# A change to a kernel

A Trainium2 kernel in Tile for eight cores. Each change is traced through the code before it is run; then its result is given, and at the end why.

## The inputs

From the reference program:

~~~python
kernel_name = 'mk_adaln_d1_jaxref_r8_296332'
~~~

The reference program's inputs, by name, type and shape, before any split over the cores:

~~~text
L0_attn_x: bfloat16 [16, 256, 128]
L0_attn_W: bfloat16 [128, 384]
L0_attn_b: bfloat16 [384]
L0_ffn_gamma_light: bfloat16 [128]
L0_ffn_wq_light: bfloat16 [128, 512]
L0_ffn_wkv_light: bfloat16 [128, 1024]
L0_ffn_wo_light: bfloat16 [512, 128]
L0_ffn_q_routing_token: bfloat16 [128]
L0_ffn_kv_routing_token: bfloat16 [128]
L0_ffn_gamma_heavy: bfloat16 [128]
L0_ffn_wq_heavy: bfloat16 [128, 512]
L0_ffn_wkv_heavy: bfloat16 [1024, 128]
L0_ffn_wo_heavy: bfloat16 [512, 128]
L0_c: bfloat16 [16, 128]
L0_wmod: bfloat16 [128, 768]
~~~

## The kernel

This version passes the check below. Parts that the changes do not touch are left out, as marked.

~~~python
import math
import random
import numpy as np
import concourse.bass as bass
from concourse import mybir
F32 = mybir.dt.float32
BF = mybir.dt.bfloat16
ALU = mybir.AluOpType
AF = mybir.ActivationFunctionType
EN = mybir.EngineType
SH = ("core_a", "core_b", "hbm")
LN2 = math.log(2.0)
KF = 144.0
# ... lines 14 to 20 stand in the diff
    def __init__(self, buf, idx, chain=()):
        self.buf, self.idx, self.chain = buf, idx, chain
    def __getitem__(self, idx):
        return View(self.buf, self.idx, self.chain + (("__getitem__", (idx,), {}),))
# ... lines 25 to 28 left out
    def get(self):
        v = self.buf.tile[self.idx]
        for name, a, k in self.chain:
            v = getattr(v, name)(*a, **k)
        return v
    def mask(self):
        idx = self.idx if isinstance(self.idx, tuple) else (self.idx,)
        p = idx[0]
        if isinstance(p, slice) and p.start is not None and p.stop is not None and p.start % 64 == 0 and p.stop % 64 == 0:
            p = slice(p.start // 64, p.stop // 64)
        else:
            p = slice(None)
        m = np.zeros(self.buf.mshape, bool)
        m[(p,) + idx[1:]] = True
        return m.reshape(-1)
class Buf:
    def __init__(self, name, shape, dt, ring=None, tile=None, ready=0.0):
        self.name, self.shape, self.dt, self.ring, self.tile, self.ready = name, shape, dt, ring, tile, ready
        self.mshape = (2,) + tuple(shape[1:])
        self.acc = []
        self.psum = ring is not None
# ... lines 50 to 60 stand in the diff
            def __getattr__(self, meth):
                return lambda *a, **k: rec.record([(name, meth, a, k)])
        return E()
    def __enter__(self):
        self.cur = []
        return self
    def __exit__(self, *exc):
        calls, self.cur = self.cur, None
        self.add([("tensor", sum(self.cost("tensor", c) for c in calls), calls)], calls)
    def flex(self, *alts):
        self.add([(a[0], self.cost(a[0], a), [a]) for a in alts], [alts[0]])
    def record(self, call):
        if self.cur is not None:
            self.cur += call
        else:
            e = call[0][0]
            self.add([(e, self.cost(e, call[0]), call)], call)
    @staticmethod
    def views(call):
        _, meth, a, k = call
        vs = [v for v in a if isinstance(v, View)] + [v for n, v in k.items() if isinstance(v, View) and n != "out"]
        out = k.get("out")
        if out is None:
            out, vs = vs[0], vs[1:]
        return out, vs
    def cost(self, eng, call):
        out, ins = self.views(call)
        m = out.mask()
        full = m.reshape(2, -1).any(0).sum()
        n = float(full)
# ... lines 91 to 115 stand in the diff
            for v in ins:
                acc.append((v.buf, v.mask(), False))
            acc.append((out.buf, out.mask(), True))
        for buf, m, w in acc:
            op.ready = max(op.ready, buf.ready)
            if buf not in op.bufs:
                op.bufs.append(buf)
            for o, om, ow in buf.acc:
                if o is not op and (w or ow or (buf.psum and o.opts[0][0] != opts[0][0])) and (buf.psum and not (w or ow) or (m & om).any()):
                    op.deps.add(o)
        for a in acc:
            a[0].acc.append((op, a[1], a[2]))
        for d in op.deps:
            d.succ.append(op)
        self.ops.append(op)
    LAT = {"tensor": 110.0, "vector": 120.0, "scalar": 150.0, "gpsimd": 150.0}
    def levels(self):
# ... lines 133 to 141 stand in the diff
            for b in op.bufs:
                if b.ring:
                    touch[b] = touch.get(b, 0) + 1
        done = {b: 0.0 for b in touch}
        slots = {r: [None] * k for r, (_, k) in self.rings.items()}
        has = set()
        free = {"tensor": 0.0, "vector": 0.0, "scalar": 0.0, "gpsimd": 0.0}
        ready = [op for op in self.ops if not left[op]]
        start, end, eng = {}, {}, {}
# ... lines 151 to 174 stand in the diff
            order.append(op)
            for b in op.bufs:
                if b.ring:
                    if b not in has:
                        sl = slots[b.ring]
# ... lines 180 to 184 left out
            for q in op.succ:
                base[q] = max(base[q], s + c + self.LAT[e])
                left[q] -= 1
                if not left[q]:
# ... lines 189 to 202 stand in the diff
        pos = {op: i for i, op in enumerate(order)}
        last = 0.0
        for op in sorted(order, key=lambda o: (start[o], pos[o])):
            e = eng[op]
            if e == "tensor":
# ... lines 208 to 222 stand in the diff
    with tc.sbuf_pool(name="sb", bufs=1) as sb, \
            tc.psum_pool(name="psa", bufs=2) as psa, \
            tc.psum_pool(name="psm", bufs=3) as psm, \
            tc.psum_pool(name="psn", bufs=1) as psn:
        rec = Recorder(nc, {"a": (psa, 2), "m": (psm, 3)})
        V, S, G, T = nc.vector, nc.scalar, nc.gpsimd, nc.tensor
        D = nc.sync.dma_start
        uid = [0]
        def st(name, shape, dt=F32, ready=0.0):
            return Buf(name, shape, dt, tile=sb.tile(shape, dt, name=name), ready=ready)
        def ring(r, shape, dt=F32):
            uid[0] += 1
            return Buf("%s%d" % (r, uid[0]), list(shape), dt, ring=r)
        def pa(name, shape=(128, 2, 512), dt=F32):
            return ring("a", shape, dt)
        def pm(name, shape=(128, 512), dt=F32):
            return ring("m", shape, dt)
        S.preload_act_table_set("natural_log_exp_and_others")
        xb = [st("xb%d" % b, [128, 2, 128], BF, 2700.0 + 700 * b) for b in range(2)]
# ... lines 242 to 245 left out
        W = st("W", [128, 384], BF, 4900.0)
# ... lines 247 to 252 left out
        D(out=crow.tile[:], in_=ins["L0_c"][:])
        D(out=xb[0].tile[:], in_=xr[:, 0:2, :])
        D(out=xb[1].tile[:], in_=xr[:, 2:4, :])
        D(out=wmod.tile[:], in_=ins["L0_wmod"][:])
        D(out=brow.tile[:], in_=ins["L0_attn_b"][:].rearrange("(t d) -> t d", t=3))
        D(out=W.tile[:], in_=ins["L0_attn_W"][:])
        D(out=rows2.tile[0:1, :], in_=ins["L0_ffn_gamma_light"][:].unsqueeze(0))
        D(out=rows2.tile[1:2, :], in_=ins["L0_ffn_gamma_heavy"][:].unsqueeze(0))
        D(out=rows2.tile[2:3, :], in_=ins["L0_ffn_q_routing_token"][:].unsqueeze(0))
        D(out=wl.tile[:, 0:512], in_=ins["L0_ffn_wq_light"][:])
        D(out=wl.tile[:, 512:1536], in_=ins["L0_ffn_wkv_light"][:])
        D(out=wkvh.tile[:], in_=ins["L0_ffn_wkv_heavy"][:].rearrange("(h p) d -> p h d", p=128))
        D(out=wqh.tile[:], in_=ins["L0_ffn_wq_heavy"][:])
        D(out=wol.tile[:], in_=ins["L0_ffn_wo_light"][:].rearrange("(k p) d -> p k d", p=128))
        D(out=woh.tile[:], in_=ins["L0_ffn_wo_heavy"][:].rearrange("(k p) d -> p k d", p=128))
        def select(t, n, cmp, fill, cm=1, step=-1):
            G.affine_select(out=t, in_=t, compare_op=cmp, fill=fill, base=0, pattern=[[step, n]], channel_multiplier=cm)
        idb = st("idb", [128, 128], BF, 1550.0)
        G.memset(idb.tile[:], 1.0)
        select(idb.tile[:], 128, ALU.is_equal, 0.0)
        eps = st("eps", [128, 1], F32, 1400.0)
        V.memset(eps.tile[:], 1e-5)
        ones = st("ones", [128, 128], BF, 1400.0)
# ... lines 276 to 291 stand in the diff
        V.memset(vv.tile[:, :, :, :, 64:65], 1.0)
# ... lines 293 to 303 stand in the diff
        silu = st("silu", [128, 2], BF)
        mod = st("mod", [128, 6, 2])
        mod1 = st("mod1", [128, 2, 2])
        xn = st("xn", [128, 4, 128], BF)
        h1T = st("h1T", [128, 2, 256], BF)
        bvb = st("bvb", [128, 128], BF)
        gsg = st("gsg", [128, 2, 2])
        gab = st("gab", [128, 2, 2])
        gate = st("gate", [128, 2, 2])
        dg = st("dg", [128, 2, 2, 128], BF)
        Wv = st("Wv", [128, 2, 128], BF)
        gbb = st("gbb", [128, 2, 128])
        qk = st("qk", [128, 2, 2, 256], BF)
        P1 = st("P1", [128, 2, 384], BF)
        x1 = st("x1", [128, 4, 128])
        R1 = st("R1", [128, 4])
        z = st("z", [128, 4, 128])
        h2 = st("h2", [128, 512])
        sq = st("sq", [128, 512], BF)
        xh = st("xh", [128, 512], BF)
        rnb = st("rnb", [128, 512])
        wlg = st("wlg", [128, 1536], BF)
        wqg = st("wqg", [128, 512], BF)
        wh = st("wh", [128, 2, 512], BF)
        wo = st("wo", [128, 2, 2, 4, 128], BF)
# ... lines 329 to 335 stand in the diff
        S.activation(sg[:, :], cols[:, 0:2], AF.Exp, scale=-1.0)
        V.tensor_scalar(sg[:, :], sg[:, :], 1.0, None, op0=ALU.add)
        V.reciprocal(sg[:, :], sg[:, :])
        V.tensor_mul(silu[:, :], sg[:, :], cols[:, 0:2])
# ... lines 340 to 358 left out
        def norm(l, dst, src, b):
            for c in range(2):
                i = 2 * b + c
                V.tensor_scalar(dst[:, i, :], src[b][:, c, :] if l == 0 else src[:, i, :], mv[:, l, i, 0:1], rs[:, l, i:i + 1],
                                op0=ALU.subtract, op1=ALU.mult)
        def tpose(l, b):
            tp = pm("tp", [128, 256], F32 if l else BF)
            with rec:
# ... lines 367 to 411 stand in the diff
                T.matmul(o1[:, 1, :], P1[:, b, 128:256], v1[:, 2 * b, :], start=True, stop=False)
                T.matmul(o1[:, 1, :], P1[:, b, 256:384], v1[:, 2 * b + 1, :], start=False, stop=True)
            V.reciprocal(R1[:, 2 * b:2 * b + 2], o1[:, :, 128])
# ... lines 415 to 419 left out
            tp = tpose(1, b)
            sl = slice(b * 256, (b + 1) * 256)
            S.activation(sq[:, sl], tp[:, :], AF.Square, scale=mod1[:, 1, b:b + 1], bias=mod[:, 3, b:b + 1])
            V.tensor_scalar(h2[:, sl], tp[:, :], mod1[:, 1, b:b + 1], mod[:, 3, b:b + 1], op0=ALU.mult, op1=ALU.add)
            ssb = pm("ssb", [128, 256])
            T.matmul(ssb[:, :], ones[:, :], sq[:, sl], start=True, stop=True)
# ... lines 426 to 431 stand in the diff
        rT3 = pm("rT3", [128, 4], BF)
        T.transpose(rT3[:, 0:3], rows2[:, :], idb[0:3, 0:3])
        V.tensor_copy(cols[:, 5:8], rT3[:, 0:3])
# ... lines 435 to 437 left out
        for i in range(2):
            kvp = pa("kvp", [128, 4, 128], BF)
            with rec:
                for h in range(4):
                    T.transpose(kvp[:, h, :], wkvh[:, 4 * i + h, :], idb[:, :])
            S.activation(wh[:, :, i * 256:(i + 1) * 256].rearrange("p kv (h d) -> p kv h d", h=4),
                         kvp[:, :, :].rearrange("p h (kv d) -> p kv h d", kv=2), AF.Copy, scale=cols[:, 6:7])
# ... lines 445 to 524 stand in the diff
        kT = st("kT", [128, 2, 4, 512], BF)
        qT = st("qT", [128, 2, 4, 512], BF)
        acc = st("acc", [128, 4, 128])
        res = st("res", [128, 4, 128], BF)
        PL = st("PL", [128, 4, 2, 4, 128], BF)
        PH = st("PH", [128, 2, 2, 8, 256], BF)
        RR = st("RR", [128, 2, 4, 2, 4])
        on = st("on", [128, 2, 4, 2, 4, 64], BF)
        oT = st("oT", [128, 2, 4, 4, 128], BF)
        def wcol(w, lo, n):
            buf, o = w
# ... lines 536 to 553 stand in the diff
                for n in range(2):
                    T.matmul(p[:, n, :], xh[:, (c + n) * 128:(c + n + 1) * 128], wcol(WV[i], 0, 512), start=True, stop=True)
            evac(vv[:, i, c:c + 2, :, 0:64], p[:, :, :].rearrange("p n (h d) -> p n h d", h=8))
        def light_scores(w):
            sc = pa("sc")
            tk = slice(w * 128, (w + 1) * 128)
            with rec:
                for j in range(4):
                    for hf in range(2):
                        ps = slice(hf * 64, hf * 64 + 64)
                        T.matmul(sc[:, hf, j * 128:(j + 1) * 128], kT[ps, 0, j, tk], qT[ps, 0, j, tk], start=True, stop=True)
            S.activation(PL[:, w].rearrange("p a b c -> p a (b c)"), sc[:, :, :], AF.Exp, scale=0.125)
        def heavy_scores(b, jp, kc):
            qs = slice(b * 256, (b + 1) * 256)
            tk = slice(b * 256 + kc * 128, b * 256 + kc * 128 + 128)
            sc = pa("sc")
            with rec:
                for jj in range(2):
                    j = 2 * jp + jj
                    for hf in range(2):
                        ps = slice(hf * 64, hf * 64 + 64)
                        T.matmul(sc[:, hf, jj * 256:(jj + 1) * 256], kT[ps, 1, j, tk], qT[ps, 1, j, qs], start=True, stop=True)
            S.activation(PH[:, b, kc, 4 * jp:4 * jp + 4, :].rearrange("p (jj hf) q -> p hf jj q", hf=2),
                         sc[:, :, :].rearrange("p hf (jj q) -> p hf jj q", jj=2), AF.Exp, scale=0.125)
# ... lines 578 to 586 left out
        def out_chunk(i, c):
# ... lines 588 to 594 left out
            with rec:
                for k in range(4):
                    T.matmul(y[:, :], oT[:, i, c, k, :], wo[:, i, b, k, :], start=k == 0, stop=k == 3)
            if i == 0:
# ... lines 599 to 604 stand in the diff
            out_chunk(0, w)
        def heavy_av(c):
            b, qh = c // 2, c % 2
# ... lines 608 to 651 stand in the diff
~~~

## The check

Each version is built for the chip and then run in the instruction-level simulator with its race detector on. The run must end, and the outputs must be finite and agree with the reference within bounds. A version can fail by a data race, a semaphore race, a deadlock, NaN or inf, wrong values, a read of memory that it has not written, or a refusal by the build. The simulator fills memory that was never written with NaN and refuses most reads of bytes that still belong to an earlier tile. Tile gives a tile its slot at its first write; tiles of one tag take their slots in the order in which the code first writes them, while other ready work may be reordered; a deadlock over slots is found when the kernel is built. The race detector takes semaphore waits and drains, with what follows from them, as order. Queue order serves between TensorE's matmuls and transposes, except in the row-tile case below; on another engine it does not order a compute instruction's write after an earlier compute instruction's read, whatever the distance. It also counts as data races, when nothing orders them, two engines on one PSUM bank and 32-partition quadrant, reads included; two matmuls from different row tiles of one tiling mode into one bank and quadrant; and two Pool instructions in which different Q7 cores both read or both write the same 16 partitions, the cores being counted from each operand's start partition. A wait on an engine's compute instruction covers its earlier compute instructions. Most reads of SBUF or PSUM bytes last written under another tensor's name are refused, padding included.

## Change 1, to the kernel above

~~~diff
--- before.py
+++ after.py
@@ -14,7 +14,8 @@
 NT = 50
 SOLVES = 6
 OFF, CLAMP = 40.0, 87.0
-TRIES = [(w, 0, 0.0) for w in (0.0, 0.02, 0.05, 0.1, 0.2, 0.4, 0.8)]
+FILL = 0.75
+TRIES = [(w, b, win, s, n) for w in (1.0, 2.0) for b in (0.0, 1000.0) for win in (10.0, 50.0) for s, n in ((0, 0.0), (1, 1000.0), (2, 1000.0), (3, 3000.0), (4, 3000.0))]
 def input_shard_spec():
     return {"L0_attn_x": (SH, None, None), "L0_c": (SH, None)}
 class View:
@@ -50,11 +51,11 @@
     def __getitem__(self, idx):
         return View(self, idx)
 class Op:
-    __slots__ = ("n", "opts", "calls", "deps", "succ", "bufs", "ready", "bl", "start", "end", "eng")
+    __slots__ = ("n", "opts", "calls", "deps", "succ", "bufs", "ready", "bl", "part")
 class Recorder:
     def __init__(self, nc, rings):
         self.nc, self.rings = nc, rings
-        self.ops, self.cur = [], None
+        self.ops, self.cur, self.part, self.last, self.direct = [], None, 1, [], False
     def engine(self, name):
         rec = self
         class E:
@@ -91,25 +92,41 @@
         aps = sum(v.idx != slice(None) and v.buf.shape != out.buf.shape and not v.chain and v.mask().reshape(2, -1).any(0).sum() == 1 for v in ins)
         if eng == "tensor":
             f32 = ins[0].buf.dt == F32 or ins[1].buf.dt == F32
-            return max(60.0, (2.2 if f32 else 0.55) * n)
+            half = 0.5 if ins[0].mask().reshape(2, -1).any(1).sum() == 1 and ins[0].buf.shape[0] == 128 else 1.0
+            return max(264.0 if f32 else 40.0, (2.1 if f32 else 0.52) * n * half)
         if eng == "scalar":
             return 60 + 0.833 * n + 93 * aps
         if eng == "vector":
+            if call[1] == "tensor_tensor_scan":
+                return 190.0
             if call[1] == "bn_stats":
                 return 202.0
-            half = any(v.buf.psum and v.buf.dt == BF for v in ins) and aps == 0
-            return 66 + (0.52 if half else 1.04) * n + 60 * aps
+            ps = [v.buf.dt for v in ins if v.buf.psum]
+            fast = BF in ps or not ps and out.buf.dt == BF and all(v.buf.dt == BF for v in ins if v.mask().reshape(2, -1).any(0).sum() > 1)
+            return 66 + (0.52 if fast else 1.04) * n + (60 if ps else 28) * aps
         if call[1] == "affine_select":
             return 240.0
         if call[1] == "tensor_copy":
-            return 60 + 0.96 * n
-        if call[1] == "tensor_mul":
-            return 2.2 * n
-        return 60 + n if call[3].get("op0") == ALU.mult else 5.4 * n
+            return 123 + 0.84 * n
+        if call[1] in ("tensor_mul", "tensor_sub"):
+            return 137 + 1.9 * n
+        return 232 + 0.84 * n if call[3].get("op0") == ALU.mult else 5.4 * n
+    def do(self, bufs, calls):
+        for b in bufs:
+            if b.ring and b.tile is None:
+                pool, _ = self.rings[b.ring]
+                b.tile = pool.tile(list(b.shape), b.dt, name=b.name, tag=b.ring)
+        for en, meth, a, k in calls:
+            f = getattr(getattr(self.nc, en), meth)
+            f(*[v.get() if isinstance(v, View) else v for v in a],
+              **{n: v.get() if isinstance(v, View) else v for n, v in k.items()})
     def add(self, opts, calls):
+        if self.direct:
+            self.do([v.buf for c in calls for v in c[2] + tuple(c[3].values()) if isinstance(v, View)], opts[0][2])
+            return
         op = Op()
         op.n, op.opts, op.calls, op.deps, op.succ, op.bufs = len(self.ops), opts, calls, set(), [], []
-        op.ready = 0.0
+        op.ready, op.part = 0.0, self.part
         acc = []
         for c in calls:
             out, ins = self.views(c)
@@ -133,9 +150,11 @@
         for op in reversed(self.ops):
             c, e = op.opts[0][1], op.opts[0][0]
             op.bl = c + max((self.LAT[e] + s.bl for s in op.succ), default=0.0)
-    def simulate(self, w, seed, noise):
+    def simulate(self, w, boost, win, seed, noise):
         rnd = random.Random(seed)
-        pr = {op: op.bl * w + rnd.random() * noise for op in self.ops}
+        pr = {op: op.bl * w - op.n * 10.0 + rnd.random() * noise + (0.0 if op.part else boost) for op in self.ops}
+        return self.run(pr, win)
+    def run(self, pr, win):
         left = {op: len(op.deps) for op in self.ops}
         touch = {}
         for op in self.ops:
@@ -151,24 +170,21 @@
         base = {op: op.ready for op in self.ops}
         order = []
         while ready:
-            best = None
+            avail = {r: min(0.0 if o is None else (done[o] + 100.0 if touch[o] == 0 else 1e9) for o in sl) for r, sl in slots.items()}
+            cand = []
             for op in ready:
                 t = base[op]
                 for b in op.bufs:
                     if b.ring and b not in has:
-                        t = max(t, min(0.0 if o is None else (done[o] + 100.0 if touch[o] == 0 else 1e9) for o in slots[b.ring]))
+                        t = max(t, avail[b.ring])
                 if t >= 1e9:
                     continue
-                for e, c, _ in op.opts:
-                    s = max(t, free[e])
-                    key = s + (c if len(op.opts) > 1 else op.opts[0][1]) * 0.0 - pr[op]
-                    if len(op.opts) > 1:
-                        key += 0.001 * (s + c)
-                    if best is None or key < best[0]:
-                        best = (key, op, e, s, c)
-            if best is None:
+                e, c, _ = min(op.opts, key=lambda o: max(t, free[o[0]]) + o[1])
+                cand.append((max(t, free[e]), op, e, c))
+            if not cand:
                 return None
-            _, op, e, s, c = best
+            lim = min(x[0] for x in cand) + win
+            s, op, e, c = max((x for x in cand if x[0] <= lim), key=lambda x: pr[x[1]])
             ready.remove(op)
             start[op], end[op], eng[op] = s, s + c, e
             free[e] = s + c
@@ -189,14 +205,17 @@
                     ready.append(q)
         if len(order) < len(self.ops):
             return None
-        return max(end.values()), order, start, end, eng
+        t = 0.0
+        for f in sorted(end[o] for o in self.last):
+            t = max(t, f + 3400.0) + 1456.0
+        return t, order, start, end, eng
     def best(self, tries):
         self.levels()
         r = None
-        for w, seed, noise in tries:
-            q = self.simulate(w, seed, noise)
+        for t in tries:
+            q = self.simulate(*t)
             if q and (r is None or q[0] < r[0]):
-                r = q + ((w, seed, noise),)
+                r = q + (t,)
         return r
     def issue(self, plan, filler=None):
         _, order, start, end, eng, _ = plan
@@ -208,15 +227,7 @@
                 if filler:
                     filler(last, start[op])
                 last = end[op]
-            for b in op.bufs:
-                if b.ring and b.tile is None:
-                    pool, _ = self.rings[b.ring]
-                    b.tile = pool.tile(list(b.shape), b.dt, name=b.name, tag=b.ring)
-            calls = next(c for x, _, c in op.opts if x == e)
-            for en, meth, a, k in calls:
-                f = getattr(getattr(self.nc, en), meth)
-                f(*[v.get() if isinstance(v, View) else v for v in a],
-                  **{n: v.get() if isinstance(v, View) else v for n, v in k.items()})
+            self.do(op.bufs, next(c for x, _, c in op.opts if x == e))
 def kernel(tc, ins, outs):
     nc = tc.nc
     out = outs[0]
@@ -276,16 +287,14 @@
         V.memset(ones.tile[:], 1.0)
         mneg = st("mneg", [128, 3, 128], BF, 2000.0)
         V.memset(mneg.tile[:], 0.0)
-        select(mneg.tile[:, 0, :], 128, ALU.is_ge, -30000.0, cm=-1, step=1)
-        select(mneg.tile[:, 2, :], 128, ALU.is_ge, -30000.0, cm=-1, step=1)
+        select(mneg.tile[:, 0, :], 128, ALU.is_ge, -1e30, cm=-1, step=1)
+        select(mneg.tile[:, 2, :], 128, ALU.is_ge, -1e30, cm=-1, step=1)
         idf = st("idf", [128, 128], F32, 2300.0)
         G.tensor_copy(idf.tile[:], idb.tile[:])
         rbias = st("rbias", [128, 1], F32, 1400.0)
         V.memset(rbias.tile[:], 0.5 * math.log(128.0) + 15 * LN2)
         v1 = st("v1", [128, 4, 129], BF, 1400.0)
         V.memset(v1.tile[:, :, 128:129], 1.0)
-        kinv = st("kinv", [128, 128], F32, 1400.0)
-        V.memset(kinv.tile[:], 1.0 / KF)
         tri = st("tri", [128, 128], BF, 1400.0)
         V.memset(tri.tile[:], 1.0)
         vv = st("vv", [128, 2, 4, 8, 65], BF, 1400.0)
@@ -293,11 +302,6 @@
         U0 = (256.0 / KF) * math.exp(OFF)
         xt = st("xt", [128, 2, NT], F32, 1400.0)
         V.memset(xt.tile[:], U0)
-        mt = st("mt", [128, 2, 2, NT], F32, 1400.0)
-        V.memset(mt.tile[:, 0], U0 * KF / 128.0)
-        V.memset(mt.tile[:, 1], 0.0)
-        sat = st("sat", [128, 2, 2, NT], BF, 1400.0)
-        V.memset(sat.tile[:], 0.0)
         V, S, G, T = (rec.engine(n) for n in ("vector", "scalar", "gpsimd", "tensor"))
         cols = st("cols", [128, 8])
         sg = st("sg", [128, 2])
@@ -329,7 +333,7 @@
         bst = st("bst", [128, 2, 4, 6])
         mv = st("mv", [128, 2, 4, 2])
         rs = st("rs", [128, 2, 4])
-        nb = Buf("nb", [128, 512], F32, tile=psn.tile([128, 512], F32, name="nb", tag="n"))
+        warm = psn.tile([128, 512], F32, name="warm", tag="n")
         rT = pm("rT", [128, 8], BF)
         T.transpose(rT[:, 0:2], crow[:, :], idb[0:2, 0:2])
         V.tensor_copy(cols[:, 0:2], rT[:, 0:2])
@@ -367,45 +371,39 @@
                 for c in range(2):
                     T.transpose(tp[:, c * 128:(c + 1) * 128], (z if l else xn)[:, 2 * b + c, :], (idf if l else idb)[:, :])
             return tp
+        nmr = st("nmr", [128, 2])
         for b in range(2):
+            rec.part = b
             bn(0, xb, b)
-            norm(0, xn, xb, b)
+            if b == 0:
+                norm(0, xn, xb, b)
+            else:
+                V.scalar_tensor_tensor(nmr[:, :], mv[:, 0, 2:4, 0], -1.0, rs[:, 0, 2:4], op0=ALU.mult, op1=ALU.mult)
+                for c in range(2):
+                    a = (xn[:, 2 + c, :], xb[1][:, c, :], rs[:, 0, 2 + c:3 + c], nmr[:, c:c + 1]), dict(op0=ALU.mult, op1=ALU.add)
+                    rec.flex(("vector", "tensor_scalar") + a, ("gpsimd", "tensor_scalar") + a)
         for b in range(2):
+            rec.part = b
             tp = tpose(0, b)
             if b == 0:
                 V.tensor_scalar(h1T[:, b, :], tp[:, :], mod1[:, 0, b:b + 1], mod[:, 0, b:b + 1], op0=ALU.mult, op1=ALU.add)
             else:
                 S.activation(h1T[:, b, :], tp[:, :], AF.Identity, scale=mod1[:, 0, b:b + 1], bias=mod[:, 0, b:b + 1])
+        rec.part = 0
         rT2 = pm("rT2", [128, 4], BF)
         T.transpose(rT2[:, 0:3], brow[:, :], idb[0:3, 0:3])
         V.tensor_copy(cols[:, 2:5], rT2[:, 0:3])
-        V.tensor_copy(bvb[:, :], cols[:, 4:5].broadcast_to([128, 128]))
-        for b in range(2):
-            V.tensor_scalar(dg[:, 0, b, :], idb[:, :], gate[:, 0, b:b + 1], None, op0=ALU.mult)
-            G.tensor_scalar(dg[:, 1, b, :], idb[:, :], gate[:, 1, b:b + 1], 1.0, op0=ALU.mult, op1=ALU.mult)
+        a = (bvb[:, :], cols[:, 4:5].broadcast_to([128, 128])), {}
+        rec.flex(("vector", "tensor_copy") + a, ("gpsimd", "tensor_copy") + a)
+        for i in range(2):
+            for b in range(2):
+                a = (dg[:, i, b, :], idb[:, :], gate[:, i, b:b + 1], 1.0), dict(op0=ALU.mult, op1=ALU.mult)
+                rec.flex(("vector", "tensor_scalar") + a, ("gpsimd", "tensor_scalar") + a)
         gps = pm("gps", [128, 256])
         T.matmul(gps[:, :], ones[:, :], dg[:, 0].rearrange("p b d -> p (b d)"), start=True, stop=True)
         for b in range(2):
             V.tensor_mul(Wv[:, b, :], gps[:, b * 128:(b + 1) * 128], W[:, 256:384])
-        for b in range(2):
-            pq = pm("pq", [128, 256]), pm("pk", [128, 256])
-            for i in range(2):
-                T.matmul(pq[i][:, :], W[:, i * 128:(i + 1) * 128], h1T[:, b, :], start=True, stop=True)
-            V.tensor_scalar(qk[:, b, 1, :], pq[1][:, :], cols[:, 3:4], None, op0=ALU.add)
-            S.activation(qk[:, b, 0, :], pq[0][:, :], AF.Identity, bias=cols[:, 2:3])
-            sc = pa("sc1", [128, 384])
-            with rec:
-                T.matmul(sc[:, :], idb[:, :], mneg[:, :, :].rearrange("p a b -> p (a b)"), start=True, stop=False)
-                T.matmul(sc[:, 0:256], qk[:, b, 1, 0:128], qk[:, b, 0, :], start=False, stop=False)
-                T.matmul(sc[:, 256:384], qk[:, b, 1, 128:256], qk[:, b, 0, 128:256], start=False, stop=True)
-            S.activation(P1[:, b, :], sc[:, :], AF.Exp, scale=128 ** -0.5)
-            pv = pm("pv", [128, 2, 128])
-            with rec:
-                for c in range(2):
-                    T.matmul(pv[:, c, :], bvb[:, :], dg[:, 0, b, :], start=True, stop=False)
-                    T.matmul(pv[:, c, :], h1T[:, b, c * 128:(c + 1) * 128], Wv[:, b, :], start=False, stop=True)
-            rec.flex(("vector", "tensor_copy", (v1[:, 2 * b:2 * b + 2, 0:128], pv[:, :, :]), {}),
-                     ("scalar", "copy", (v1[:, 2 * b:2 * b + 2, 0:128], pv[:, :, :]), {}))
+        def after_scores(b):
             o1 = pa("o1", [128, 2, 129])
             with rec:
                 T.matmul(o1[:, 0, :], P1[:, b, 0:128], v1[:, 2 * b, :], start=True, stop=True)
@@ -426,6 +424,28 @@
             S.activation(rnb[:, sl], ssb[:, :], AF.Ln, scale=float(2 ** 30))
             S.activation(rnb[:, sl], rnb[:, sl], AF.Exp, scale=-0.5, bias=rbias[:, :])
             V.scalar_tensor_tensor(xh[:, sl], rnb[:, sl], 1e12 * math.sqrt(128.0), h2[:, sl], op0=ALU.min, op1=ALU.mult)
+        for b in range(2):
+            rec.part = b
+            pq = pm("pq", [128, 256]), pm("pk", [128, 256])
+            for i in range(2):
+                T.matmul(pq[i][:, :], W[:, i * 128:(i + 1) * 128], h1T[:, b, :], start=True, stop=True)
+            V.tensor_scalar(qk[:, b, 1, :], pq[1][:, :], cols[:, 3:4], None, op0=ALU.add)
+            S.activation(qk[:, b, 0, :], pq[0][:, :], AF.Identity, bias=cols[:, 2:3])
+            sc = pa("sc1", [128, 384])
+            with rec:
+                T.matmul(sc[:, :], idb[:, :], mneg[:, :, :].rearrange("p a b -> p (a b)"), start=True, stop=False)
+                T.matmul(sc[:, 0:256], qk[:, b, 1, 0:128], qk[:, b, 0, :], start=False, stop=False)
+                T.matmul(sc[:, 256:384], qk[:, b, 1, 128:256], qk[:, b, 0, 128:256], start=False, stop=True)
+            S.activation(P1[:, b, :], sc[:, :], AF.Exp, scale=128 ** -0.5)
+            pv = pm("pv", [128, 2, 128])
+            with rec:
+                for c in range(2):
+                    T.matmul(pv[:, c, :], bvb[:, :], dg[:, 0, b, :], start=True, stop=False)
+                    T.matmul(pv[:, c, :], h1T[:, b, c * 128:(c + 1) * 128], Wv[:, b, :], start=False, stop=True)
+            rec.flex(("vector", "tensor_copy", (v1[:, 2 * b:2 * b + 2, 0:128], pv[:, :, :]), {}),
+                     ("scalar", "copy", (v1[:, 2 * b:2 * b + 2, 0:128], pv[:, :, :]), {}))
+            after_scores(b)
+        rec.part = 1
         gps1 = pm("gps1", [128, 256])
         T.matmul(gps1[:, :], ones[:, :], dg[:, 1].rearrange("p b d -> p (b d)"), start=True, stop=True)
         S.copy(gbb[:, :, :], gps1[:, :].rearrange("p (b d) -> p b d", b=2))
@@ -445,80 +465,113 @@
         for i, w in enumerate((wol, woh)):
             for b in range(2):
                 G.tensor_mul(wo[:, i, b], w[:, :, :], gbb[:, b, :].unsqueeze(1).broadcast_to([128, 4, 128]))
+        M1 = NT - 1
+        NG = 384
+        good = st("good", [128, NG], BF, 1400.0)
+        nc.vector.memset(good.tile[:], 1.0)
+        def between(lo, hi, v, a, b):
+            n = v.mask().reshape(2, -1).any(0).sum()
+            for o, x, op in ((lo, a, ALU.is_ge), (hi, b, ALU.is_le)):
+                G.tensor_scalar(good[:, o:o + n], v, x, 1.0, op0=op, op1=ALU.mult)
+        between(0, 4, R1[:, 0:4], 1e-30, 1e25)
         scol = st("scol", [128, 4])
         E4 = st("E4", [128, 2, 2])
-        scp = nb[:, 200:204]
-        with rec:
-            for c in range(4):
-                T.matmul(nb[:, 200 + c:201 + c], h2[:, c * 128:(c + 1) * 128], cols[:, 7:8], start=True, stop=True)
-        V.tensor_scalar(E4[:, :, :].rearrange("p a b -> p (a b)"), scp, OFF, CLAMP, op0=ALU.add, op1=ALU.min)
-        S.activation(E4[:, :, :], E4[:, :, :], AF.Exp)
-        V.tensor_copy(scol[:, :], scp)
-        M1 = NT - 1
-        at = st("at", [128, 2, NT])
-        def nw(i):
-            return nb[:, i * 2 * NT:(i + 1) * 2 * NT]
-        for _ in range(SOLVES):
-            V.tensor_tensor(sat[:, :, :, 1:NT], E4[:, :, :].rearrange("p b h -> p h b").unsqueeze(3).broadcast_to([128, 2, 2, M1]),
-                            xt[:, :, 0:M1].unsqueeze(1).broadcast_to([128, 2, 2, M1]), op=ALU.is_ge)
+        Es = st("Es", [128, 2, 2, 2], BF)
+        at = st("at", [128, 2, M1])
+        below = st("below", [128, 2, 2, M1], BF)
+        def scores(b):
+            scp = pm("scp", [128, 2])
             with rec:
                 for h in range(2):
-                    T.matmul(nw(0), ones[:, :], sat[:, h].rearrange("p b n -> p (b n)"), start=h == 0, stop=h == 1)
-            for h in range(2):
-                for b in range(2):
-                    V.tensor_scalar(mt[:, h, b, 1:NT], xt[:, b, 0:M1], E4[:, b, h:h + 1], E4[:, b, h:h + 1], op0=ALU.is_gt, op1=ALU.mult)
-            with rec:
-                for h in range(2):
-                    T.matmul(nw(1), kinv[:, :], mt[:, h].rearrange("p b n -> p (b n)"), start=h == 0, stop=h == 1)
-            V.tensor_scalar(at[:, :, :].rearrange("p b n -> p (b n)"), nw(0), 1.0 / KF, None, op0=ALU.mult)
-            V.tensor_tensor_scan(xt[:, :, :].rearrange("p b n -> p (b n)"), at[:, :, :].rearrange("p b n -> p (b n)"),
-                                 nw(1), 0.0, op0=ALU.mult, op1=ALU.add)
-        srp = pm("srp")
+                    c = 2 * b + h
+                    T.matmul(scp[:, h:h + 1], h2[:, c * 128:(c + 1) * 128], cols[:, 7:8], start=True, stop=True)
+            V.tensor_copy(scol[:, 2 * b:2 * b + 2], scp[:, :])
+            return scp
+        above = st("above", [128, 2, 2, M1], BF)
+        def newton(b):
+            scp = scores(b)
+            V.tensor_scalar(E4[:, b, :], scp[:, :], OFF, CLAMP, op0=ALU.add, op1=ALU.min)
+            S.activation(E4[:, b, :], E4[:, b, :], AF.Exp)
+            V.tensor_scalar(Es[:, 0, b, :], E4[:, b, :], 1.0 / KF, None, op0=ALU.mult)
+            V.scalar_tensor_tensor(Es[:, 1, b, :], E4[:, b, :], 1.0 / KF, Es[:, 0, b, :], op0=ALU.mult, op1=ALU.subtract)
+            xbc = xt[:, b, 0:M1].unsqueeze(1).broadcast_to([128, 2, M1])
+            ebc = E4[:, b, :].unsqueeze(2).broadcast_to([128, 2, M1])
+            for _ in range(SOLVES):
+                V.tensor_tensor(below[:, b], xbc, ebc, op=ALU.is_gt)
+                nw = pm("nw", [128, 2, M1])
+                with rec:
+                    for h in range(2):
+                        T.matmul(nw[:, 0, :], ones[:, :], below[:, b, h, :], start=h == 0, stop=h == 1)
+                    for h in range(2):
+                        for i in range(2):
+                            T.matmul(nw[:, 1, :], Es[:, i, b, h:h + 1].broadcast_to([128, 128]), below[:, b, h, :],
+                                     start=h + i == 0, stop=h + i == 2)
+                V.tensor_scalar(at[:, b, :], nw[:, 0, :], -1.0 / KF, 256.0 / KF, op0=ALU.mult, op1=ALU.add)
+                V.tensor_tensor_scan(xt[:, b, 1:NT], at[:, b, :], nw[:, 1, :], U0, op0=ALU.mult, op1=ALU.add)
+            V.tensor_tensor(above[:, b], xbc, ebc, op=ALU.is_gt)
+        for b in range(2):
+            rec.part = b
+            newton(b)
+        ab = above[:, :, :, :].rearrange("p b h n -> p (b h n)")
+        G.tensor_sub(ab, ab, below[:, :, :, :].rearrange("p b h n -> p (b h n)"))
+        G.tensor_mul(ab, ab, ab)
+        G.tensor_scalar(good[:, 136:332], ab, -1.0, 1.0, op0=ALU.mult, op1=ALU.add)
         scb = st("scb", [128, 4, 128])
-        G.tensor_copy(scb[:, :, :], scol[:, :].unsqueeze(2).broadcast_to([128, 4, 128]))
-        with rec:
-            for c in range(4):
-                T.transpose(srp[:, c * 128:(c + 1) * 128], scb[:, c, :], idf[:, :])
         srow = st("srow", [128, 512])
-        rec.flex(("scalar", "copy", (srow[:, :], srp[:, :]), {}), ("vector", "tensor_copy", (srow[:, :], srp[:, :]), {}))
+        def score_rows():
+            srp = pm("srp")
+            G.tensor_copy(scb[:, :, :], scol[:, :].unsqueeze(2).broadcast_to([128, 4, 128]))
+            with rec:
+                for c in range(4):
+                    T.transpose(srp[:, c * 128:(c + 1) * 128], scb[:, c, :], idf[:, :])
+            rec.flex(("scalar", "copy", (srow[:, :], srp[:, :]), {}), ("vector", "tensor_copy", (srow[:, :], srp[:, :]), {}))
         gt = st("gt", [128, 4, 256], BF)
         eq = st("eq", [128, 4, 128], BF)
-        for c in range(4):
-            b, hh = c // 2, c % 2
-            base = b * 256
-            sc = scol[:, c:c + 1]
-            dgr = srow[:, base + hh * 128: base + hh * 128 + 128]
-            ot = srow[:, base + (1 - hh) * 128: base + (1 - hh) * 128 + 128]
-            G.tensor_scalar(gt[:, c, (1 - hh) * 128:(1 - hh) * 128 + 128], ot, sc, 1.0,
-                            op0=ALU.is_le if hh == 0 else ALU.is_lt, op1=ALU.mult)
-            G.tensor_scalar(gt[:, c, hh * 128:hh * 128 + 128], dgr, sc, 1.0, op0=ALU.is_lt, op1=ALU.mult)
-            G.tensor_scalar(eq[:, c, :], dgr, sc, 1.0, op0=ALU.is_equal, op1=ALU.mult)
-            G.affine_select(out=eq[:, c, :], in_=eq[:, c, :], compare_op=ALU.is_gt, fill=0.0, base=0,
-                            pattern=[[1, 128]], channel_multiplier=-1)
+        sel = st("sel", [128, 2, 2])
+        def ranks():
+            for c in range(4):
+                b, hh = c // 2, c % 2
+                base = b * 256
+                sc = scol[:, c:c + 1]
+                dgr = srow[:, base + hh * 128: base + hh * 128 + 128]
+                ot = srow[:, base + (1 - hh) * 128: base + (1 - hh) * 128 + 128]
+                G.tensor_scalar(gt[:, c, (1 - hh) * 128:(1 - hh) * 128 + 128], ot, sc, 1.0,
+                                op0=ALU.is_le if hh == 0 else ALU.is_lt, op1=ALU.mult)
+                G.tensor_scalar(gt[:, c, hh * 128:hh * 128 + 128], dgr, sc, 1.0, op0=ALU.is_lt, op1=ALU.mult)
+                G.tensor_scalar(eq[:, c, :], dgr, sc, 1.0, op0=ALU.is_equal, op1=ALU.mult)
+                G.affine_select(out=eq[:, c, :], in_=eq[:, c, :], compare_op=ALU.is_gt, fill=0.0, base=0,
+                                pattern=[[1, 128]], channel_multiplier=-1)
+            rk = pm("rk", [128, 4])
+            with rec:
+                for b in range(2):
+                    for ih in range(2):
+                        c = 2 * b + ih
+                        o = rk[:, c:c + 1]
+                        for jh in range(2):
+                            T.matmul(o, gt[:, 2 * b + jh, ih * 128:(ih + 1) * 128], ones[:, 0:1], start=jh == 0, stop=False)
+                        T.matmul(o, eq[:, c, :], ones[:, 0:1], start=False, stop=True)
+            V.tensor_scalar(sel[:, :, :].rearrange("p a b -> p (a b)"), rk[:, :], 127.5, None, op0=ALU.is_lt)
+        score_rows()
+        ranks()
         G.affine_select(out=tri[:, :], in_=tri[:, :], compare_op=ALU.is_ge, fill=0.0, base=0, pattern=[[1, 128]], channel_multiplier=-1)
-        sel = st("sel", [128, 2, 2])
-        with rec:
-            for b in range(2):
-                for ih in range(2):
-                    c = 2 * b + ih
-                    o = nb[:, 204 + c:205 + c]
-                    for jh in range(2):
-                        T.matmul(o, gt[:, 2 * b + jh, ih * 128:(ih + 1) * 128], ones[:, 0:1], start=jh == 0, stop=False)
-                    T.matmul(o, eq[:, c, :], ones[:, 0:1], start=False, stop=True)
-        V.tensor_scalar(sel[:, :, :].rearrange("p a b -> p (a b)"), nb[:, 204:208], 127.5, None, op0=ALU.is_lt)
+        pr = pm("pr", [128, 6])
         sat4 = st("sat4", [128, 2, 2], BF)
         V.tensor_tensor(sat4[:, :, :], E4[:, :, :], xt[:, :, M1:NT].broadcast_to([128, 2, 2]), op=ALU.is_ge)
         with rec:
-            T.matmul(nb[:, 208:210], tri[:, :], sat4[:, :, 0], start=True, stop=True)
-            T.matmul(nb[:, 210:212], tri[:, :], sat4[:, :, 1], start=True, stop=False)
-            T.matmul(nb[:, 210:212], ones[:, :], sat4[:, :, 0], start=False, stop=True)
-            T.matmul(nb[:, 212:214], ones[:, :], sat4[:, :, 0], start=True, stop=False)
-            T.matmul(nb[:, 212:214], ones[:, :], sat4[:, :, 1], start=False, stop=True)
+            T.matmul(pr[:, 0:2], tri[:, :], sat4[:, :, 0], start=True, stop=True)
+            T.matmul(pr[:, 2:4], tri[:, :], sat4[:, :, 1], start=True, stop=False)
+            T.matmul(pr[:, 2:4], ones[:, :], sat4[:, :, 0], start=False, stop=True)
+            T.matmul(pr[:, 4:6], ones[:, :], sat4[:, :, 0], start=True, stop=False)
+            T.matmul(pr[:, 4:6], ones[:, :], sat4[:, :, 1], start=False, stop=True)
         asel = st("asel", [128, 2, 2])
-        V.scalar_tensor_tensor(asel[:, :, :], nb[:, 208:212].rearrange("p (h b) -> p b h", h=2), 128.5, sat4[:, :, :], op0=ALU.is_lt, op1=ALU.mult)
+        V.scalar_tensor_tensor(asel[:, :, :], pr[:, 0:4].rearrange("p (h b) -> p b h", h=2), 128.5, sat4[:, :, :], op0=ALU.is_lt, op1=ALU.mult)
         many = st("many", [128, 2, 2], mybir.dt.uint8)
-        V.tensor_scalar(many[:, :, :], nb[:, 212:214].unsqueeze(2).broadcast_to([128, 2, 2]), 127.5, None, op0=ALU.is_gt)
+        V.tensor_scalar(many[:, :, :], pr[:, 4:6].unsqueeze(2).broadcast_to([128, 2, 2]), 127.5, None, op0=ALU.is_gt)
         V.copy_predicated(sel[:, :, :], many[:, :, :], asel[:, :, :])
+        fine = st("fine", [128, 2, 2])
+        V.scalar_tensor_tensor(fine[:, :, :], xt[:, :, M1:NT].broadcast_to([128, 2, 2]), 1e-30, E4[:, :, :], op0=ALU.mult, op1=ALU.is_le)
+        V.scalar_tensor_tensor(good[:, 332:336].rearrange("p (a b) -> p a b", a=2), sel[:, :, :], 0.5, fine[:, :, :], op0=ALU.is_lt, op1=ALU.max)
+        V.tensor_scalar(good[:, 336:338], xt[:, :, M1], 1e-25, None, op0=ALU.is_ge)
         WQ = ((wlg, 0), (wqg, 0))
         WK = ((wlg, 512), (wh, 0))
         WV = ((wlg, 1024), (wh, 1))
@@ -536,18 +589,13 @@
             return buf[:, o, lo:lo + n] if buf is wh else buf[:, o + lo:o + lo + n]
         def evac(dst, src):
             rec.flex(("scalar", "copy", (dst, src), {}), ("vector", "tensor_copy", (dst, src), {}))
-        def proj(dst, w, i, j):
-            for b in range(2):
-                p = pm("pp", [128, 256])
-                sl = slice(b * 256, (b + 1) * 256)
-                T.matmul(p[:, :], wcol(w[i], j * 128, 128), xh[:, sl], start=True, stop=True)
-                evac(dst[:, i, j, sl], p[:, :])
-        def proj2(dst, w, i, j):
-            p = pa("pp")
-            with rec:
-                for n in range(2):
-                    T.matmul(p[:, n, :], wcol(w[i], (j + n) * 128, 128), xh[:, :], start=True, stop=True)
-            evac(dst[:, i, j:j + 2, :], p[:, :, :])
+        def proj(dst, w, i, b):
+            p = pa("pp", [128, 4, 256])
+            sl = slice(b * 256, (b + 1) * 256)
+            with rec:
+                for j in range(4):
+                    T.matmul(p[:, j, :], wcol(w[i], j * 128, 128), xh[:, sl], start=True, stop=True)
+            evac(dst[:, i, :, sl], p[:, :, :])
         def projv2(i, c):
             p = pa("pp")
             with rec:
@@ -599,6 +647,7 @@
                 V.tensor_add(acc[:, c, :], y[:, :], x1[:, c, :])
             else:
                 V.scalar_tensor_tensor(res[:, c, :], y[:, :], sel[:, b, c % 2:c % 2 + 1], acc[:, c, :], op0=ALU.mult, op1=ALU.add)
+                rec.last.append(rec.ops[-1])
         def light_av(w):
             for g in range(2):
                 av_group(0, w, g, lambda h: [(PL[:, w, h % 2, h // 2, :], vv[:, 0, w, h, :])])
@@ -608,44 +657,148 @@
             for g in range(2):
                 av_group(1, c, g, lambda h: [(PH[:, b, kc, h, qh * 128:(qh + 1) * 128], vv[:, 1, 2 * b + kc, h, :]) for kc in range(2)])
             out_chunk(1, c)
-        for j in (0, 2):
-            proj2(kT, WK, 0, j)
-            proj2(qT, WQ, 0, j)
-        light_scores(0)
-        light_scores(1)
-        projv2(0, 0)
-        light_scores(2)
-        light_scores(3)
-        light_av(0)
-        light_av(1)
-        projv2(0, 2)
-        proj2(kT, WK, 1, 0)
-        proj2(qT, WQ, 1, 0)
-        light_av(2)
-        light_av(3)
-        heavy_scores(0, 0, 0)
-        heavy_scores(0, 0, 1)
-        projv2(1, 0)
-        proj2(kT, WK, 1, 2)
-        proj2(qT, WQ, 1, 2)
-        heavy_scores(0, 1, 0)
-        heavy_scores(0, 1, 1)
-        heavy_av(0)
-        heavy_av(1)
-        projv2(1, 2)
-        for jp in range(2):
-            for kc in range(2):
-                heavy_scores(1, jp, kc)
-        heavy_av(2)
-        heavy_av(3)
+        def feed_forward(light_scores, heavy_scores):
+            for b in range(2):
+                rec.part = b
+                proj(kT, WK, 0, b)
+                proj(qT, WQ, 0, b)
+                light_scores(2 * b)
+                light_scores(2 * b + 1)
+                projv2(0, 2 * b)
+                proj(kT, WK, 1, b)
+                proj(qT, WQ, 1, b)
+                light_av(2 * b)
+                light_av(2 * b + 1)
+                projv2(1, 2 * b)
+                for jp in range(2):
+                    for kc in range(2):
+                        heavy_scores(b, jp, kc)
+                heavy_av(2 * b)
+                heavy_av(2 * b + 1)
+                if not rec.direct:
+                    between(8 + 16 * b, 72 + 16 * b, RR[:, 0, 2 * b:2 * b + 2].rearrange("p c g h -> p (c g h)"), 1e-30, 1e25)
+                    between(40 + 16 * b, 104 + 16 * b, RR[:, 1, 2 * b:2 * b + 2].rearrange("p c g h -> p (c g h)"), 1e-30, 1e25)
+        feed_forward(light_scores, heavy_scores)
+        bad = st("bad", [1, 4])
+        tot = st("tot", [1, 1])
+        junk = st("junk", [1, 64])
+        cnt = pm("cnt", [1, 64])
+        with rec:
+            for i in range(NG // 64):
+                T.matmul(cnt[:, :], ones[:, 0:1], good[:, i * 64:(i + 1) * 64], start=i == 0, stop=i == NG // 64 - 1)
+        V.tensor_scalar(junk[:, :], cnt[:, :], 1.0, 0.0, op0=ALU.mult, op1=ALU.add, accum_out=tot[:, :])
+        V.tensor_scalar(bad[:, :], tot[:, :].broadcast_to([1, 4]), 128.0 * NG - 0.5, None, op0=ALU.is_lt)
+        def filler(a, b):
+            for _ in range(int((b - max(a, 300.0)) * (0.97 / 107.0 if a < 5000.0 else FILL / 66.0))):
+                nc.tensor.matmul(warm[:, 0:128], ones.tile[:], ones.tile[:], start=True, stop=True)
         plan = rec.best(TRIES)
         with tc.manual_schedule(engines={EN.PE, EN.DVE, EN.Activation, EN.Pool}):
-            rec.issue(plan)
+            rec.issue(plan, filler)
         every = sb.tile([128, 8, 4, 128], BF, name="every")
+        bads = sb.tile([1, 8, 4], F32, name="bads")
         orr = out[:].flatten_outer_dims().rearrange("(r c p) d -> p c r d", r=8, p=128)
-        with tc.collective(replica_groups=[list(range(8))], shared_outs=[every[:]], sems=4) as cc:
-            for c in range(4):
+        seq = [c for _, c in sorted((plan[3][rec.last[c]], c) for c in range(4))]
+        GROUPS = [list(range(8))]
+        with tc.collective(replica_groups=GROUPS, shared_outs=[every[:], bads[:]], sems=5) as cc:
+            for n, c in enumerate(seq):
+                if n == 3:
+                    cc.remote_dma_broadcast_einops(bads[:], bad.tile[:], remote_sem=cc.sems[4], repeat="R p f -> S p R f")
                 cc.remote_dma_broadcast_einops(every[:, :, c, :], res.tile[:, c, :], remote_sem=cc.sems[c], repeat="R p f -> S p R f")
-            for c in range(4):
+            for n, c in enumerate(seq):
+                if n == 3:
+                    cc.wait_inc(cc.sems[4], 16, acquire=[bads[:]])
                 cc.wait_inc(cc.sems[c], 16, acquire=[every[:, :, c, :]])
                 D(out=orr[:, c], in_=every[:, :, c, :])
+        worst = sb.tile([1, 1], F32, name="worst")
+        again = sb.tile([1, 1], mybir.dt.int32, name="again")
+        nc.vector.tensor_reduce(out=worst[:], in_=bads[:].rearrange("p r f -> p (r f)"), op=ALU.max, axis=mybir.AxisListType.X)
+        nc.vector.tensor_copy(again[:], worst[:])
+        rv = nc.values_load(again[0:1, 0:1], min_val=0, max_val=1)
+        rec.direct = True
+        PS = st("PS", [128, 4, 256], BF)
+        SM = st("SM", [128, 4])
+        L1 = st("L1", [128, 256])
+        Pq = st("Pq", [128, 256], BF)
+        a2 = st("a2", [128, 2])
+        lse = st("lse", [128, 2])
+        ww = st("ww", [128, 2, 256])
+        tt = st("tt", [128, 2, 256])
+        jk = st("jk", [128, 256])
+        X = mybir.AxisListType.X
+        def safe_attn1(b):
+            G.memset(P1[:, b, :], 0.0)
+            for qc in range(2):
+                n = (qc + 1) * 128
+                sc = pa("sc1", [128, 256])
+                T.matmul(sc[:, 0:n], qk[:, b, 0, qc * 128:(qc + 1) * 128], qk[:, b, 1, 0:n], start=True, stop=True)
+                V.tensor_scalar(L1[:, 0:n], sc[:, 0:n], 128 ** -0.5, None, op0=ALU.mult)
+                G.affine_select(out=L1[:, n - 128:n], in_=L1[:, n - 128:n], compare_op=ALU.is_ge, fill=-9e15, base=0,
+                                pattern=[[-1, 128]], channel_multiplier=1)
+                V.tensor_reduce(out=SM[:, 0:1], in_=L1[:, 0:n], op=ALU.max, axis=X)
+                V.tensor_scalar(SM[:, 1:2], SM[:, 0:1], -1.0, None, op0=ALU.mult)
+                S.activation(Pq[:, 0:n], L1[:, 0:n], AF.Exp, bias=SM[:, 1:2])
+                tp = pm("tps", [128, 256], BF)
+                for k in range(qc + 1):
+                    T.transpose(tp[:, k * 128:(k + 1) * 128], Pq[:, k * 128:(k + 1) * 128], idb[:, :])
+                V.tensor_copy(P1[:, b, qc * 128:qc * 128 + n], tp[:, 0:n])
+        def safe_router():
+            for b in range(2):
+                scores(b)
+            score_rows()
+            sv = srow[:, :].rearrange("p (b n) -> p b n", b=2)
+            V.tensor_copy(ww[:, :, :], sv)
+            for i in range(NT):
+                V.tensor_tensor(tt[:, :, :], sv, ww[:, :, :], op=ALU.subtract)
+                V.tensor_reduce(out=lse[:, :], in_=tt[:, :, :], op=ALU.max, axis=X)
+                V.tensor_scalar(SM[:, 0:2], lse[:, :], -1.0, None, op0=ALU.mult)
+                for b in range(2):
+                    S.activation(jk[:, :], tt[:, b, :], AF.Exp, bias=SM[:, b:b + 1], accum_out=a2[:, b:b + 1])
+                S.activation(a2[:, :], a2[:, :], AF.Ln)
+                V.scalar_tensor_tensor(a2[:, :], a2[:, :], -1.0, lse[:, :], op0=ALU.mult, op1=ALU.subtract)
+                V.tensor_scalar(a2[:, :], a2[:, :], math.log(KF), None, op0=ALU.add)
+                for b in range(2):
+                    V.tensor_scalar(ww[:, b, :], sv[:, b, :], a2[:, b:b + 1], 0.0, op0=ALU.add, op1=ALU.max)
+            for b in range(2):
+                for v, n in ((srow[:, b * 256:(b + 1) * 256], 256), (scol[:, 2 * b:2 * b + 2], 2)):
+                    V.tensor_scalar(v, v, a2[:, b:b + 1], 0.0, op0=ALU.add, op1=ALU.min)
+            S.activation(srow[:, :], srow[:, :], AF.Exp)
+            S.activation(scol[:, :], scol[:, :], AF.Exp)
+            ranks()
+        def safe_probs(sc, nh, n, put):
+            V.tensor_reduce(out=SM[:, 0:nh], in_=sc[:, :, :], op=ALU.max, axis=X)
+            V.tensor_scalar(SM[:, 0:nh], SM[:, 0:nh], -0.125, None, op0=ALU.mult)
+            for h in range(nh):
+                S.activation(PS[:, h, 0:n], sc[:, h, :], AF.Exp, scale=0.125, bias=SM[:, h:h + 1])
+                for k in range(n // 128):
+                    tp = pm("tps", [128, 128], BF)
+                    T.transpose(tp[:, :], PS[:, h, k * 128:(k + 1) * 128], idb[:, :])
+                    V.tensor_copy(put(h, k), tp[:, :])
+        def safe_light(w):
+            tk = slice(w * 128, (w + 1) * 128)
+            for hf in range(2):
+                ps = slice(hf * 64, hf * 64 + 64)
+                sc = pa("sc", [128, 4, 128])
+                for j in range(4):
+                    T.matmul(sc[:, j, :], qT[ps, 0, j, tk], kT[ps, 0, j, tk], start=True, stop=True)
+                safe_probs(sc, 4, 128, lambda h, k: PL[:, w, hf, h, :])
+        def safe_heavy(b, jp, kc):
+            tk = slice(b * 256 + kc * 128, b * 256 + kc * 128 + 128)
+            ks = slice(b * 256, (b + 1) * 256)
+            for hf in range(2):
+                ps = slice(hf * 64, hf * 64 + 64)
+                sc = pa("sc", [128, 2, 256])
+                for jj in range(2):
+                    T.matmul(sc[:, jj, :], qT[ps, 1, 2 * jp + jj, tk], kT[ps, 1, 2 * jp + jj, ks], start=True, stop=True)
+                safe_probs(sc, 2, 256, lambda h, k: PH[:, b, k, 4 * jp + 2 * h + hf, kc * 128:(kc + 1) * 128])
+        with tc.If(rv > 0):
+            for b in range(2):
+                safe_attn1(b)
+                after_scores(b)
+            safe_router()
+            feed_forward(safe_light, safe_heavy)
+            with tc.collective(replica_groups=GROUPS, shared_outs=[every[:]], sems=1) as cc:
+                cc.remote_dma_broadcast_einops(every[:].rearrange("p r c d -> p r (c d)"), res.tile[:].rearrange("p c d -> p (c d)"),
+                                               remote_sem=cc.sems[0], repeat="R p f -> S p R f")
+                cc.wait_inc(cc.sems[0], 16, acquire=[every[:]])
+                for c in range(4):
+                    D(out=orr[:, c], in_=every[:, :, c, :])
~~~

### Trace

1. Hunks in order.
 - `TRIES` becomes 5-tuples and `FILL` is added.
 - `Op.__slots__` loses `start`, `end`, `eng` and gains `part`. `Recorder` gains `part`, `last`, `direct`.
 - The cost formulas change; `do` is added; `add` gets a direct branch.
 - `simulate`/`run` choose among candidates inside a window; the plan's time comes from `self.last`.
 - `mneg` fill becomes -1e30; `kinv`, `mt`, `sat` go; `nb` (tag n) becomes `warm`.
 - Block 1's norm goes partly to Pool; `bvb` and `dg` become flexible; `after_scores` becomes a function.
 - The router is rewritten per block: `scp`, `nw`, `rk`, `pr`, `srp` on ring m; new `good`, `Es`, `below`, `above`, `fine`.
 - `proj` takes [128, 4, 256] on ring a; `feed_forward` is a function.
 - `cnt`, `junk`, `tot`, `bad` summarise `good`; `filler` is passed; `bads` is broadcast on `cc.sems[4]`.
 - `rv` guards an `If` with a safe recomputation.

2. Scheduler plumbing. `for w in ... for b in ... for win in ... for s, n` gives `(w, b, win, s, n)`, matching `simulate(self, w, boost, win, seed, noise)`. `run` returns `t, order, start, end, eng`; `best` adds `(t,)`, six fields, matching `_, order, start, end, eng, _ = plan`. `plan[3]` is `end`, so `plan[3][rec.last[c]]` sorts chunks by end time. Are the dropped slots still used? The printed code uses the dicts `start[op]`, `eng[op]`. Closed.

3. PSUM space. Ring a: [128, 2, 512] fp32 is 4096 bytes per partition, two banks; two slots make four. `proj`'s [128, 4, 256] fp32 is also 4096 bytes. Ring m: three banks; `warm`: one. Total 8. Each `p[:, j, :]` is 1024 bytes, so j = 0, 1 lie in bank 0 and j = 2, 3 in bank 1; no matmul crosses a bank.

4. Accumulation groups in `nw`. Row 0: h=0 starts, h=1 stops. Row 1 in order (h,i) = (0,0) start, (0,1), (1,0), (1,1) stop, since `h + i == 2` holds only at the last. Row 1's start clears the bits of the whole bank, as the Trainium skill's PSUM page states, but row 0 has finished by then and its data stays. The same holds in `pr`: each pair of columns completes before the next start. `rk` columns too.

5. Newton values. `below` is x > E, so the count of E >= x is 256 minus `nw[:, 0]`, and `at = (256 - nw[:, 0])/KF`. `nw[:, 1]` is the sum of E/KF where x > E, carried as a bf16 high and low part. The scan starts from U0, the value of `xt[:, b, 0]`, and writes 1..49. This matches the removed recurrence up to about 2^-17 relative. E is at most exp(87), about 6e37; divided by 144 and summed over 256 stays near 1.1e38, finite.

6. `mneg` at -1e30: identity times it adds zeros and -1e30, and `AF.Exp` with scale 128**-0.5 gives 0. Finite.

7. `good` columns: R1 0:8; RR 8:40 and 40:72 for i=0 and i=1 low bounds, 72:104 and 104:136 for the high ones (b adds 16, each view 2·2·4 = 16). 136:332 is 196 = 4·49. 332:336, 336:338. The rest stays 1 from `nc.vector.memset(good.tile[:], 1.0)`. `NG // 64` is 6, so `cnt` sums all 384 columns. No overlap and no hole.

8. The last two Vector instructions before the plan. Writer: `V.tensor_scalar(junk[:, :], cnt[:, :], ..., accum_out=tot[:, :])`. Reader: `V.tensor_scalar(bad[:, :], tot[:, :].broadcast_to([1, 4]), ...)`. Does the recorder see the first as a write of `tot`? `views` collects `[v for n, v in k.items() if isinstance(v, View) and n != "out"]`, and takes one output: `out, vs = vs[0], vs[1:]`. For the writer the list is `junk`, `cnt`, `tot`; `out` is `junk`, and `ins` is `cnt`, `tot`.

9. Then in `add`, `for v in ins: acc.append((v.buf, v.mask(), False))` records `tot` as read, and only `junk` gets `True`. For the reader, `tot` is again `False` and `bad` is `True`. The dependency test needs `(w or ow or (buf.psum and ...))`. For `tot`: w False, ow False, and `tot` comes from `st`, so `ring` is None and `psum` False. No edge. For `bad` there is no earlier access. So the `bad` operation has an empty `deps`.

10. Could creation order still put it last? `ready = [op for op in self.ops if not left[op]]` contains it from the start. `op.ready` is the maximum of `tot.ready` and `bad.ready`, both the default 0.0. In `run`, t = base = 0.0 with no ring buffer, so its start is `max(0.0, free["vector"])` = 0.0 on the first trip. `lim = min(...) + win` is 10 or 50. Candidates that read preset tiles begin at 1400 or later (`tri` 1400, `xb` 2700 and 3400, `W` 4900). `crow`'s ready time is left out; an operation on it is a TensorE transpose and would not occupy Vector anyway.

11. Priority: `op.bl * w - op.n * 10.0` is low for `bad`, whose n is near the end. That matters only among candidates within `lim`. While Vector is idle at time 0, `bad` keeps the minimum start, so it is taken as soon as nothing else starts within 10 or 50 ns. No noise value (at most 3000) changes the filter on start time. A middle trip would only matter if Vector had never been idle; it waits for the first input, so the case does not arise. The writer, which depends on `cnt` and through `good` on every `RR`, starts at the end of the plan.

12. `issue` walks `sorted(order, key=lambda o: (start[o], pos[o]))`. So the `bad` instruction is issued first, reading `tot.tile` when nothing has written it: `st("tot", [1, 1])` has no memset, and the only writer is the accumulator output issued later. `tc.manual_schedule` names EN.DVE among its engines, so the order in which `issue` walks the operations is the issued order; semaphores generated from accesses cannot make a later write serve an earlier read.

13. Is another write of `tot` hidden? The memsets on lines 293 to 303 are printed in the diff; the unprinted lines run before `tot` is created or concern other buffers, and the name `tot` first appears in this change. Nothing else covers it.

14. The remaining `accum_out`, in `safe_router`, runs with `rec.direct = True`, so `do` issues in code order and Tile sees the real access. That one closes. The `bads` exchange uses its own semaphore index 4 with `sems=5`, and waits before the fourth chunk; each core sends once. Closed.

15. Weighing. The missing edge on `tot` is met on every try, at the first Vector instruction of the plan: a read of memory never written. The later consequence, a meaningless `bad` and so a meaningless `rv`, comes after that. No other fault was found. Forecast: the check stops on a read of an unwritten tile.

Verdict before the run: it reads memory that it has not written, or goes out of bounds (chance of passing: 6 in 100).

### Result

The version read memory that it had not written, or went out of bounds.

~~~text
concourse.bass_interp.WorkerFailure: Worker process crashed during simulation: 1 (exit code 1), 3 (exit code 1), 4 (exit code 1), 5 (exit code 1), 6 (exit code 1), 7 (exit code 1), 8 (exit code 1)
Worker 1 raised RuntimeError: Attempt to read data for sbuf tensor tot_220 (id: 85) accessed memory that's uninitialized
(The other workers' errors are in this exception's `raised`, and on stderr.)
~~~

## Trying a fix

Steps 8 to 12 name this fault. The tot_220 of worker 1's message is the `tot` tile that `bad` reads before the `accum_out=tot[:, :]` instruction is issued. The repair must record `accum_out` as a write in `add`, so that every recorded reader gets its edge.

~~~diff
--- before.py
+++ after.py
@@ -134,4 +134,7 @@
                 acc.append((v.buf, v.mask(), False))
             acc.append((out.buf, out.mask(), True))
+            if isinstance(c[3].get("accum_out"), View):
+                v = c[3]["accum_out"]
+                acc.append((v.buf, v.mask(), True))
         for buf, m, w in acc:
             op.ready = max(op.ready, buf.ready)
~~~

The `junk` operation now writes `tot`, so `bad` depends on it and starts after `cnt` and every flag in `good`. No tile, semaphore or PSUM bank is added. The extra edge changes priorities slightly, and the plan may change with them. The main risk is a fault behind the early read: the flag exchange, the `If` or the rewritten router ran to no result before. Their traced arithmetic holds, so passing is likelier than not. Chance of passing: 77 in 100.

The patched version passed the check.

The run confirms that the missing write was the fault and that nothing else stops the check; the version was not run on a chip. The patch cures it: `bad` now waits for its real producer. It takes back no part of the change. `accum_out` still counts as an input as well, which adds no edge here, only a term in the estimated cost. The pass does not show that the body of `tc.If(rv > 0)` was executed.

## Why change 1 failed

The rule comes from the recorder's code: `add` makes an edge on an SBUF buffer only where one of the two accesses is recorded as a write, so each output keyword has to be recorded as one. Before the change no printed recorded call had `accum_out`, so nothing printed met this gap in `add`. A chip would be harmed: the emitted program reads `tot` before it is computed, so the flag guarding the safe recomputation would come from stale bytes.

The trace in hindsight. The forecast was right, by the right cause: steps 8 and 9 decided it, reading `views` and the dependency test. In step 13, the hunk that starts at line 293 with `U0` does print all eleven lines up to 303, and `tot` is created later; what it says of unprinted lines is likely, not shown. Step 14 misreads one point: `cc.wait_inc` on `cc.sems[4]` does not wait before the fourth chunk, since it executes nothing there; it makes this core's later accesses of `bads` wait for the count; the step's conclusion stands. Steps 10 and 11 took the start as 0.0 although `crow`'s ready time and some early operations are left out; the exact position was therefore partly a guess, and the message confirms only that the read came before the write. Step 15's "No other fault was found" is supported as far as the check goes: the patched version passes with only the recorded accesses changed.

To carry over. When a kernel builds its own dependency graph from call arguments, check that each newly used output keyword, such as `accum_out`, is recorded as a write before trusting the order it plans.
